# A change to a kernel

A Trainium2 kernel in Tile for eight cores. Each change is traced through the code before it is run; then its result is given, and at the end why.

## The inputs

From the reference program:

~~~python
kernel_name = 'mk_seq_preln_d2_jaxref_r8_01507e'
~~~

The reference program's inputs, by name, type and shape, before any split over the cores:

~~~text
L0_attn_x: bfloat16 [4, 512, 256]
L0_attn_Wq: bfloat16 [256, 2048]
L0_attn_bq: bfloat16 [2048]
L0_attn_Wk: bfloat16 [256, 2048]
L0_attn_bk: bfloat16 [2048]
L0_attn_Wv: bfloat16 [256, 2048]
L0_attn_bv: bfloat16 [2048]
L0_attn_Wo: bfloat16 [2048, 256]
L0_attn_bo: bfloat16 [256]
L0_ffn_w_router: bfloat16 [256, 8]
L0_ffn_w_fc: bfloat16 [8, 256, 256]
L0_ffn_w_proj: bfloat16 [8, 256, 256]
L1_attn_w_qkv: bfloat16 [256, 768]
L1_attn_w_out: bfloat16 [256, 256]
L1_ffn_gate_w: bfloat16 [256, 16]
L1_ffn_w1: bfloat16 [16, 256, 176]
L1_ffn_w3: bfloat16 [16, 256, 176]
L1_ffn_w2: bfloat16 [16, 176, 256]
~~~

## The kernel

This version passes the check below.

~~~python
from concourse import bass, mybir
from concourse.libnrt import CoreAddress, get_dma_mask_from_physical, logical_to_physical_core_id
BF = mybir.dt.bfloat16
F16 = mybir.dt.float16
F32 = mybir.dt.float32
ET = mybir.EngineType
AF = mybir.ActivationFunctionType
ALU = mybir.AluOpType
P = 128
AB = ("core_a", "core_b")
def input_shard_spec():
    return {
        "L0_attn_x": (AB, None, None),
        "L0_attn_Wk": (None, "hbm"),
        "L0_attn_bk": ("hbm",),
        "L0_attn_Wv": (None, "hbm"),
        "L0_attn_bv": ("hbm",),
        "L0_attn_Wo": ("hbm", None),
        "L1_attn_w_out": ("hbm", None),
    }
def route(arm, rank):
    base = arm.logical - arm.logical % 8
    me = logical_to_physical_core_id(arm.logical, 0)
    to = logical_to_physical_core_id(base + rank, 0)
    addr = CoreAddress.from_physical(to)
    return dict(pid=addr.pnc, routing_id=addr.rid, dma_engine_mask=get_dma_mask_from_physical(me, to))
class Kernel:
    def __init__(self, tc, ins, out):
        self.tc, self.nc, self.ins, self.out = tc, tc.nc, ins, out
    def run(self):
        tc = self.tc
        with (
            tc.sbuf_pool(name="const", bufs=1) as const,
            tc.sbuf_pool(name="work", bufs=2) as work,
            tc.psum_pool(name="psum", bufs=1) as psum,
        ):
            self.const, self.work, self.psum = const, work, psum
            with tc.manual_schedule():
                self.body()
    def ps(self, tag="p", dt=F32):
        n = {"a": 2, "p": 3, "o": 2, "t": 1}[tag]
        return self.psum.tile([P, 512 if dt == F32 else 1024], dt, name="ps_" + tag, tag=tag, bufs=n)
    def loads(self):
        nc, const, ins = self.nc, self.const, self.ins
        self.half = half = nc.partition_id() % 2
        c = lambda name, shape, dt=BF: const.tile(shape, dt, name=name)
        x = ins["L0_attn_x"]
        self.x_all = x_all = c("x_all", [P, 4, 256])
        xr = x[0].rearrange("(a p) c -> p a c", p=P)
        for a in range(2):
            nc.sync.dma_start(out=x_all[:, 2 * a:2 * a + 2, :], in_=xr[:, 2 * a:2 * a + 2, :])
        self.brow = brow = c("brow", [32, P])
        nc.scalar.dma_start(out=brow[0:16, :], in_=ins["L0_attn_bq"][:].rearrange("(s p) -> s p", p=P))
        nc.scalar.dma_start(out=brow[16:24, :], in_=ins["L0_attn_bk"][:].rearrange("(s p) -> s p", p=P))
        nc.scalar.dma_start(out=brow[24:32, :], in_=ins["L0_attn_bv"][:].rearrange("(s p) -> s p", p=P))
        self.wk = wk = c("wk", [P, 2, 1024])
        self.wv = wv = c("wv", [P, 2, 1024])
        self.wq = wq = c("wq", [P, 2, 2048])
        wqr = ins["L0_attn_Wq"][:, :].rearrange("(k p) n -> p k n", p=P)
        nc.sync.dma_start(out=wk[:], in_=ins["L0_attn_Wk"][:, :].rearrange("(k p) n -> p k n", p=P))
        for i in range(2):
            nc.sync.dma_start(out=wq[:, :, i * 1024:(i + 1) * 1024], in_=wqr[:, :, i * 1024:(i + 1) * 1024])
        nc.sync.dma_start(out=wv[:], in_=ins["L0_attn_Wv"][:, :].rearrange("(k p) n -> p k n", p=P))
        self.bo = bo = c("bo", [P, 256])
        nc.sync.dma_start(out=bo[:], in_=ins["L0_attn_bo"][:].unsqueeze(0).to_broadcast([P, 256]))
        self.wo = wo = c("wo", [P, 8, 256])
        nc.sync.dma_start(out=wo[:], in_=ins["L0_attn_Wo"][:, :].rearrange("(h p) n -> p h n", p=P))
        wr0b = c("wr0b", [P, 2, 8])
        nc.sync.dma_start(out=wr0b[:], in_=ins["L0_ffn_w_router"][:, :].rearrange("(k p) e -> p k e", p=P))
        wr1b = c("wr1b", [P, 2, 16])
        nc.sync.dma_start(out=wr1b[:], in_=ins["L1_ffn_gate_w"][:, :].rearrange("(k p) e -> p k e", p=P))
        self.wrb = {"wr0": wr0b, "wr1": wr1b}
        self.wfc = wfc = c("wfc", [P, 8, 2, 256])
        self.wpj = wpj = c("wpj", [P, 8, 2, 256])
        for e in range(0, 8, 4):
            nc.sync.dma_start(out=wfc[:, e:e + 4], in_=ins["L0_ffn_w_fc"][e:e + 4].rearrange("e (k p) d -> p e k d", p=P))
            nc.sync.dma_start(out=wpj[:, e:e + 4], in_=ins["L0_ffn_w_proj"][e:e + 4].rearrange("e (k p) d -> p e k d", p=P))
        self.wqkv = wqkv = c("wqkv", [P, 2, 3, P])
        w1src = ins["L1_attn_w_qkv"][:, :].rearrange("(k p) n -> p k n", p=P)
        for j in range(3):
            nc.sync.dma_start(out=wqkv[:, :, j, :], in_=w1src[:, :, bass.ds(half * 128 + j * 256, 128)])
        self.wout = wout = c("wout", [P, 256])
        nc.sync.dma_start(out=wout[:], in_=ins["L1_attn_w_out"][:, :])
        self.w1 = w1 = c("w1", [P, 2, 16, 176])
        self.w3 = w3 = c("w3", [P, 2, 16, 176])
        self.w2 = w2 = c("w2", [P, 22, 256])
        self.load_w13(0)
    def load_w13(self, part):
        nc, ins = self.nc, self.ins
        e = 8 * part
        if part:
            for w in (self.w1, self.w3):
                nc.gpsimd.memset(w[:, :, e, 0:1], 0.0)
        for k in range(2):
            for w, n in ((self.w1, "L1_ffn_w1"), (self.w3, "L1_ffn_w3")):
                nc.sync.dma_start(out=w[:, k, e:e + 8, :], in_=ins[n][e:e + 8].rearrange("e (k p) d -> k p e d", p=P)[k])
    def load_w2(self):
        nc, const, ins, w2 = self.nc, self.const, self.ins, self.w2
        nc.gpsimd.memset(w2[:, 0:22:11, 0:1], 0.0)
        w2r = ins["L1_ffn_w2"][:, :, :].rearrange("e i c -> (e i) c").rearrange("(g n t) c -> g n t c", g=2, t=11)
        for G in range(2):
            nc.sync.dma_start(out=w2[:, 11 * G:11 * G + 11, :], in_=w2r[G])
    def consts(self):
        nc, const = self.nc, self.const
        c = lambda name, shape, dt=BF: const.tile(shape, dt, name=name)
        nc.scalar.preload_act_table_set("exp_and_others")
        g = nc.gpsimd
        self.mhalf = mhalf = c("mhalf", [P, 4], F32)
        g.memset(mhalf[:], -0.5)
        self.ident = ident = c("ident", [P, P], F16)
        self.identb = identb = c("identb", [32, 32], BF)
        self.ident32 = ident32 = c("ident32", [P, P], F32)
        for t, n in ((ident, P), (identb, 32), (ident32, P)):
            g.memset(t[:], 1.0)
            g.affine_select(out=t[:], in_=t[:], pattern=[[-1, n]], compare_op=ALU.is_equal, fill=0.0, base=0, channel_multiplier=1)
        self.v = v = c("v", [P, 4, 8, 130], F16)
        g.memset(v[:, :, :, 128:130], 1.0)
        self.v1 = v1 = c("v1", [P, 4, 8, 18], F16)
        g.memset(v1[:], 1.0)
        self.warm = warm = c("warm", [P, 512], BF)
        g.memset(warm[:], 0.0)
    def late_consts(self):
        nc, const, g = self.nc, self.const, self.nc.gpsimd
        c = lambda name, shape, dt=BF: const.tile(shape, dt, name=name)
        self.sel = sel = c("sel", [16, 2 * P], F16)
        g.memset(sel[:], 0.5)
        g.affine_select(out=sel[:], in_=sel[:], pattern=[[1, 2 * P]], compare_op=ALU.is_ge, fill=0.0, base=0, channel_multiplier=-16)
        g.affine_select(out=sel[:], in_=sel[:], pattern=[[-1, 2 * P]], compare_op=ALU.is_ge, fill=0.0, base=15, channel_multiplier=16)
        self.xb = xb = c("xb", [P, 2, 256], F32)
        for j in range(2):
            g.tensor_tensor(out=xb[:, j:j + 1, :], in0=self.x_all[:, bass.ds(self.half + 2 * j, 1), :], in1=self.bo[:].unsqueeze(1), op=ALU.add)
    def stats(self, src, n=1):
        nc, work = self.nc, self.work
        n = len(src)
        st = work.tile([P, n, 6], F32, name="st", tag="st%d" % n)
        mv = work.tile([P, n, 2], F32, name="mv", tag="mv%d" % n)
        rs = work.tile([P, n], F32, name="rs", tag="rs%d" % n)
        for b in range(n):
            nc.vector.bn_stats(out=st[:, b, :], in_=src[b])
            nc.vector.bn_aggr(out=mv[:, b, :], in_=st[:, b, :])
        nc.vector.tensor_scalar(out=rs[:], in0=mv[:, :, 1], scalar1=1e-5, scalar2=None, op0=ALU.add)
        nc.gpsimd.tensor_tensor(out=rs[:], in0=rs[:], in1=self.mhalf[:, 0:n], op=ALU.pow)
        return mv, rs
    def norm(self, out, src, mv, rs, b=0):
        self.nc.vector.tensor_scalar(out=out, in0=src, scalar1=mv[:, b, 0:1], scalar2=rs[:, b:b + 1], op0=ALU.subtract, op1=ALU.mult)
    def send(self, dst, src_of, sem):
        tc, cc = self.tc, self.cc
        for arm in tc.SwitchCoreId([ET.Pool], n=128):
            r = arm.logical % 8
            cc.remote_dma(dst, src_of(1 - r % 2), remote_sem=sem, **route(arm, r ^ 1))
        cc.wait_inc(sem, 16, acquire=[dst])
    def start(self):
        nc, const, work = self.nc, self.const, self.work
        x_all = self.x_all
        for i in range(14):
            pw = self.ps("p")
            nc.tensor.matmul(pw[:], lhsT=self.warm[:, 0:P], rhs=self.warm[:], start=True, stop=True)
        mv, rs = self.stats([x_all[:, b, :] for b in range(4)])
        xn = const.tile([P, 4, 256], F16, name="xn0")
        for b in range(4):
            self.norm(xn[:, b, :], x_all[:, b, :], mv, rs, b)
        pb = self.ps("t", BF)
        nc.tensor.transpose(pb[:, 0:32], self.brow[:], self.identb[:])
        self.bT = bT = const.tile([P, 32], F32, name="bT")
        nc.scalar.copy(bT[:], pb[:, 0:32])
        self.xT = xT = const.tile([P, 2, 512], F16, name="xT")
        for k in range(2):
            pt = self.ps("o", F16)
            for b in range(4):
                nc.tensor.transpose(pt[:, b * P:(b + 1) * P], xn[:, b, k * P:(k + 1) * P], self.ident[:])
            (nc.vector.tensor_copy if k == 0 else nc.scalar.copy)(xT[:, k, :], pt[:, 0:512])
        self.xq = xq = const.tile([P, 2, 256], F16, name="xq")
        nc.vector.tensor_copy(xq[:], xT[:, :, bass.ds(self.half * 256, 256)])
        self.kT = const.tile([P, 8, 512], F16, name="kT")
        self.qT = const.tile([P, 8, 512], F16, name="qT")
        for h in range(0, 8, 2):
            self.proj_k(h, 0)
        qv = self.qT[:].rearrange("p h (t s) -> p h t s", s=16)
        for sp in range(8):
            ps = self.ps(("p", "a", "o")[sp % 3])
            for i in range(2):
                s = 2 * sp + i
                for k in range(2):
                    nc.tensor.matmul(ps[:, i * 256:(i + 1) * 256], lhsT=self.wq[:, k, s * P:(s + 1) * P], rhs=xq[:, k, :], start=k == 0, stop=k == 1)
            for i in range(2):
                s = 2 * sp + i
                src = ps[:, i * 256:(i + 1) * 256].rearrange("p (h t) -> p h t", h=8)
                if i == 0:
                    nc.vector.tensor_scalar(out=qv[:, :, :, s], in0=src, scalar1=bT[:, s:s + 1], scalar2=None, op0=ALU.add)
                else:
                    nc.scalar.activation(qv[:, :, :, s], src, AF.Identity, bias=bT[:, s:s + 1])
        for n in range(2):
            for tb in range(2):
                self.proj_v(tb, n)
    def proj_k(self, h, j):
        nc = self.nc
        ps = self.ps("p")
        tok = slice(j * 256, (j + 1) * 256)
        for i in range(2):
            for k in range(2):
                nc.tensor.matmul(ps[:, i * 256:(i + 1) * 256], lhsT=self.wk[:, k, (h + i) * P:(h + i + 1) * P], rhs=self.xT[:, k, tok], start=k == 0, stop=k == 1)
        nc.vector.tensor_scalar(out=self.kT[:, h, tok], in0=ps[:, 0:256], scalar1=self.bT[:, 16 + h:17 + h], scalar2=None, op0=ALU.add)
        nc.scalar.activation(self.kT[:, h + 1, tok], ps[:, 256:512], AF.Identity, bias=self.bT[:, 17 + h:18 + h])
    def proj_v(self, tb, n):
        nc = self.nc
        ps = self.ps("p")
        for k in range(2):
            nc.tensor.matmul(ps[:], lhsT=self.xT[:, k, tb * P:(tb + 1) * P], rhs=self.wv[:, k, n * 512:(n + 1) * 512], start=k == 0, stop=k == 1)
        dst = self.v[:, tb, n * 4:(n + 1) * 4, 0:128]
        src = ps[:].rearrange("p (h d) -> p h d", h=4)
        (nc.vector.tensor_copy if tb % 2 == 0 else nc.scalar.copy)(dst, src)
    COLS = (((0, 0, 0, 256), (1, 128, 256, 128)), ((0, 0, 0, 256), (1, 0, 256, 256), (2, 0, 512, 256), (3, 128, 768, 128)))
    def exps(self, j, mm, scale):
        nc, work = self.nc, self.work
        pt = work.tile([P, 896], BF, name="pT", tag="pT", bufs=6)
        cols = self.COLS[j]
        for g in range(0, len(cols), 2):
            ps = self.ps("a")
            c0 = cols[g][2]
            c = 0
            for kb, q0, off, n in cols[g:g + 2]:
                mm(ps[:, off - c0:off - c0 + n], kb, j * 256 + q0, n)
                c += n
            nc.scalar.activation(pt[:, c0:c0 + c], ps[:, 0:c], AF.Exp, scale=scale)
        d0 = 512 * j
        d = pt[:].rearrange("p (a b) -> p a b", b=P)[:, 4 * j:4 * j + 3:2, :]
        nc.gpsimd.affine_select(out=d, in_=d, pattern=[[0, 2], [1, P]], compare_op=ALU.is_ge, fill=0.0, base=0, channel_multiplier=-1)
        return pt
    def pcol(self, j, kb, qb):
        for b, q0, off, n in self.COLS[j]:
            if b == kb and qb * P >= q0:
                return off + qb * P - q0
        return None
    def att0(self, j):
        nc, const, work = self.nc, self.const, self.work
        outT = self.outT[j] = const.tile([P, 8, 256], F16, name="outT%d" % j)
        rec = const.tile([P, 8, 2], F32, name="rec0%d" % j)
        scale = 1.0 / float(P) ** 0.5
        pts, ons = {}, {}
        def s(h):
            def mm(out, kb, q0, n):
                nc.tensor.matmul(out, lhsT=self.kT[:, h, kb * P:(kb + 1) * P], rhs=self.qT[:, h, q0:q0 + n], start=True, stop=True)
            pts[h] = self.exps(j, mm, scale)
        def av(h):
            po = self.ps("o")
            pv = po[:, 0:258].rearrange("p (q d) -> p q d", q=2)
            for qb in range(2):
                kbs = [kb for kb in range(4) if self.pcol(j, kb, qb) is not None]
                for kb in kbs:
                    c = self.pcol(j, kb, qb)
                    nc.tensor.matmul(pv[:, qb, :], lhsT=pts[h][:, c:c + P], rhs=self.v[:, kb, h, 0:129], start=kb == 0, stop=kb == kbs[-1])
            nc.vector.reciprocal(rec[:, h, :], pv[:, :, 128])
            on = work.tile([P, 2, P], F16, name="on", tag="on", bufs=2)
            nc.vector.tensor_tensor(out=on[:], in0=pv[:, :, 0:128], in1=rec[:, h, :].unsqueeze(2).to_broadcast([P, 2, P]), op=ALU.mult)
            ons[h] = on
        def t(h):
            pt = self.ps("t", F16)
            for qb in range(2):
                nc.tensor.transpose(pt[:, qb * P:(qb + 1) * P], ons[h][:, qb, :], self.ident[:])
            nc.scalar.activation(outT[:, h, :], pt[:, 0:256], AF.Identity, bias=self.bT[:, 24 + h:25 + h])
        s(0)
        for h in range(8):
            if h + 1 < 8:
                s(h + 1)
            if j == 0:
                if h % 2 == 0:
                    self.proj_k(h, 1)
                else:
                    self.proj_v(2 + (h // 2) % 2, h // 4)
            av(h)
            if h:
                t(h - 1)
            yield 1.1, 0.0
        t(7)
        yield 0.15, 0.4
    def wo_stage(self, j):
        nc, const, work = self.nc, self.const, self.work
        outT = self.outT[j]
        part = const.tile([P, 2, 256], F32, name="part0%d" % j)
        ps = self.ps("p")
        for i in range(2):
            for h in range(8):
                nc.tensor.matmul(ps[:, i * 256:(i + 1) * 256], lhsT=outT[:, h, i * P:(i + 1) * P], rhs=self.wo[:, h, :], start=h == 0, stop=h == 7)
        nc.scalar.copy(part[:, 0, :], ps[:, 0:256])
        nc.vector.tensor_copy(part[:, 1, :], ps[:, 256:512])
        yield from self.reduce(part, self.xb[:, j:j + 1, :], self.r0[j], self.s_r0[j], "x2", j)
    def reduce(self, part, resid, rbuf, sem, name, j):
        nc, const = self.nc, self.const
        self.send(rbuf[:], lambda o: part[:, o, :], sem)
        if name == "x2" and j == 0:
            self.load_w13(1)
            self.load_w2()
        t = const.tile([P, 1, 256], F32, name=name + "t%d" % j)
        nc.vector.tensor_tensor(out=t[:], in0=part[:, bass.ds(self.half, 1), :], in1=resid, op=ALU.add)
        yield (2.1 if name == "x2" else 0.0), 2.2
        xo = const.tile([P, 256], F32, name=name + "_%d" % j)
        nc.vector.tensor_tensor(out=xo[:], in0=t[:, 0, :], in1=rbuf[:], op=ALU.add)
        self.xcur[j] = xo
        self.lnst[j] = self.stats([xo[:]])
        yield 0.0, 2.0
    def ln_router(self, j, wr, E, pick):
        nc, work = self.nc, self.work
        xo = self.xcur[j]
        mv, rs = self.lnst[j]
        xn = work.tile([P, 256], F32, name="xn32", tag="xn32")
        self.norm(xn[:], xo[:], mv, rs)
        yield 0.0, 0.5
        pt = self.ps("t")
        for k in range(2):
            nc.tensor.transpose(pt[:, k * P:(k + 1) * P], xn[:, pick(k)], self.ident32[:])
        xT = work.tile([P, 2, P], F16, name="xT16", tag="xT16")
        xT32 = work.tile([P, 2, P], F32, name="xT32", tag="xT32")
        nc.scalar.copy(xT[:].rearrange("p k t -> p (k t)"), pt[:, 0:256])
        nc.vector.tensor_copy(xT32[:].rearrange("p k t -> p (k t)"), pt[:, 0:256])
        self.xTc[j] = xT
        yield 0.3, 0.7
        ps = self.ps("t")
        for k in range(2):
            nc.tensor.matmul(ps[:, 0:E], lhsT=xT32[:, k, :], rhs=wr[:, k, :], start=k == 0, stop=k == 1)
        tile = lambda n, w=E: work.tile([P, w], F32, name=n, tag=n + str(E))
        lg, m8, rep, nm, den, ex, w = tile("lg"), tile("m8", 8), tile("rep"), tile("nm", 1), tile("den", 1), tile("ex"), tile("wtok")
        v = nc.vector
        v.tensor_copy(lg[:], ps[:, 0:E])
        v.max(out=m8[:], in_=lg[:])
        v.tensor_scalar(out=nm[:], in0=m8[:, 0:1], scalar1=-1.0, scalar2=None, op0=ALU.mult)
        nc.scalar.activation(ex[:], lg[:], AF.Exp, bias=nm[:])
        nc.scalar.activation(den[:], m8[:, 1:2], AF.Exp, bias=nm[:])
        v.memset(m8[:, 2:8], 3.0e38)
        v.match_replace(out=rep[:], in_to_replace=m8[:], in_values=lg[:], imm_value=-3.0e38)
        v.tensor_tensor(out=rep[:], in0=rep[:], in1=lg[:], op=ALU.not_equal)
        v.tensor_scalar(out=den[:], in0=den[:], scalar1=1.0, scalar2=None, op0=ALU.add)
        v.reciprocal(den[:], den[:])
        v.scalar_tensor_tensor(out=w[:], in0=ex[:], scalar=den[:], in1=rep[:], op0=ALU.mult, op1=ALU.mult)
        self.wtok[j] = w
    def ffn0(self, j):
        nc, work, const = self.nc, self.work, self.const
        yield from self.ln_router(j, self.wr[0], 8, lambda k: slice(k * P, (k + 1) * P))
        xT, w = self.xTc[j], self.wtok[j]
        hs = {}
        self.acc = self.xcur[j]
        def up(e):
            ph = self.ps("p")
            for i in range(2):
                for d in range(2):
                    c = (2 * i + d) * P
                    for k in range(2):
                        nc.tensor.matmul(ph[:, c:c + P], lhsT=self.wfc[:, e + i, k, d * P:(d + 1) * P], rhs=xT[:, k, :], start=k == 0, stop=k == 1)
            r = work.tile([P, 512], BF, name="r", tag="r")
            nc.scalar.activation(r[:], ph[:], AF.Relu)
            h = work.tile([P, 2, 2, P], BF, name="h", tag="h")
            nc.vector.tensor_tensor(out=h[:].rearrange("p i d t -> p (i d t)"), in0=r[:], in1=r[:], op=ALU.mult)
            hs[e] = h
        def down(e):
            py = self.ps("p")
            for i in range(2):
                for d in range(2):
                    nc.tensor.matmul(py[:, i * 256:(i + 1) * 256], lhsT=hs[e][:, i, d, :], rhs=self.wpj[:, e + i, d, :], start=d == 0, stop=d == 1)
            for i in range(2):
                last = e + i == 7
                nxt = (const if last else work).tile([P, 256], F32, name="x3_%d" % j if last else "acc", **({} if last else dict(tag="acc")))
                nc.vector.scalar_tensor_tensor(out=nxt[:], in0=py[:, i * 256:(i + 1) * 256], scalar=w[:, e + i:e + i + 1], in1=self.acc[:], op0=ALU.mult, op1=ALU.add)
                self.acc = nxt
        up(0)
        yield 0.8, 1.0
        for e in range(0, 8, 2):
            if e + 2 < 8:
                up(e + 2)
            down(e)
            yield 1.1, 0.2
        self.xcur[j] = self.acc
        self.lnst[j] = self.stats([self.acc[:]])
        yield 0.0, 2.4
    def l1_setup(self):
        nc, const = self.nc, self.const
        self.q1 = const.tile([P, 2, 512], F16, name="q1")
        self.k1 = const.tile([P, 512], F16, name="k1")
        self.wqe = wqe = const.tile([P, 2, 2, P], BF, name="wqe")
        nc.gpsimd.memset(wqe[:], 0.0)
        for eo in range(2):
            for k in range(2):
                pick = lambda t: t.rearrange("p (c i d) -> p c i d", c=4, i=2)[:, :, eo, :]
                nc.gpsimd.tensor_copy(pick(wqe[:, k, eo, :]), pick(self.wqkv[:, k, 0, :]))
    def qkv1(self, j, xt, hh):
        nc = self.nc
        ps = self.ps("p")
        for eo in range(2):
            for k in range(2):
                nc.tensor.matmul(ps[:, eo * P:(eo + 1) * P], lhsT=self.wqe[:, k, eo, :], rhs=xt[:, k, :], start=k == 0, stop=k == 1)
        for k in range(2):
            nc.tensor.matmul(ps[:, 256:384], lhsT=self.wqkv[:, k, 1, :], rhs=xt[:, k, :], start=k == 0, stop=k == 1)
        for k in range(2):
            nc.tensor.matmul(ps[:, 384:512], lhsT=xt[:, k, :], rhs=self.wqkv[:, k, 2, :], start=k == 0, stop=k == 1)
        tok = bass.ds(hh * P + j * 256, P)
        nc.vector.tensor_copy(self.q1[:, :, tok], ps[:, 0:256].rearrange("p (e t) -> p e t", e=2))
        nc.scalar.copy(self.k1[:, tok], ps[:, 256:384])
        nc.vector.tensor_copy(self.v1[:, bass.ds(hh + 2 * j, 1), :, 0:16], ps[:, 384:512].rearrange("p (o h d) -> p o h d", o=1, h=8))
    def att1(self, j):
        nc, const, work = self.nc, self.const, self.work
        mv, rs = self.lnst[j]
        xo = self.xcur[j]
        xn = work.tile([P, 256], F16, name="xn16", tag="xn16")
        self.norm(xn[:], xo[:], mv, rs)
        yield 0.0, 0.5
        pt = self.ps("t", F16)
        for k in range(2):
            nc.tensor.transpose(pt[:, k * P:(k + 1) * P], xn[:, k * P:(k + 1) * P], self.ident[:])
        xT = const.tile([P, 2, P], F16, name="xT1%d" % j)
        nc.scalar.copy(xT[:].rearrange("p k t -> p (k t)"), pt[:, 0:256])
        self.send(self.xoth[j][:], lambda o: xT[:], self.s_x[j])
        yield 0.2, 0.6
        self.qkv1(j, xT, self.half)
        yield 0.6, 1.0
        self.qkv1(j, self.xoth[j], 1 - self.half)
        yield 0.6, 0.8
        po = self.ps("o")
        pv = po[:, 0:272].rearrange("p (q h d) -> p q h d", q=2, h=8)
        rec = const.tile([P, 2, 8], F32, name="rec1%d" % j)
        pts = {}
        def s(h):
            c, eo = h // 2, h % 2
            row = slice(32 * c, 32 * c + 32)
            def mm(out, kb, q0, n):
                nc.tensor.matmul(out, lhsT=self.k1[row, kb * P:(kb + 1) * P], rhs=self.q1[row, eo, q0:q0 + n], start=True, stop=True, tile_position=(32 * c, 0))
            pts[h] = self.exps(j, mm, 0.25)
        def av(h):
            for qb in range(2):
                kbs = [kb for kb in range(4) if self.pcol(j, kb, qb) is not None]
                for kb in kbs:
                    c = self.pcol(j, kb, qb)
                    nc.tensor.matmul(pv[:, qb, h, :], lhsT=pts[h][:, c:c + P], rhs=self.v1[:, kb, h, 0:17], start=kb == 0, stop=kb == kbs[-1])
        s(0)
        s(1)
        yield (0.4, 1.0)
        for h in range(8):
            if h + 2 < 8:
                s(h + 2)
            av(h)
            yield (0.7, 0.4) if j else (0.35, 0.2)
        nc.vector.reciprocal(rec[:], pv[:, :, :, 16])
        on = work.tile([P, 2, 8, 16], F16, name="on1", tag="on1")
        nc.vector.tensor_tensor(out=on[:], in0=pv[:, :, :, 0:16], in1=rec[:].unsqueeze(3).to_broadcast([P, 2, 8, 16]), op=ALU.mult)
        yield 0.0, 0.9
        pt = self.ps("t", F16)
        for qb in range(2):
            nc.tensor.transpose(pt[:, qb * P:(qb + 1) * P], on[:, qb, :, :].rearrange("p h d -> p (h d)"), self.ident[:])
        oT = work.tile([P, 256], F16, name="oT", tag="oT")
        nc.scalar.copy(oT[:], pt[:, 0:256])
        yield 0.15, 0.6
        part = const.tile([P, 2, 256], F32, name="part1%d" % j)
        ps = self.ps("p")
        for qb in range(2):
            nc.tensor.matmul(ps[:, qb * 256:(qb + 1) * 256], lhsT=oT[:, qb * P:(qb + 1) * P], rhs=self.wout[:], start=True, stop=True)
        nc.scalar.copy(part[:, 0, :], ps[:, 0:256])
        nc.vector.tensor_copy(part[:, 1, :], ps[:, 256:512])
        yield 0.3, 0.6
        yield from self.reduce(part, self.xcur[j][:].unsqueeze(1), self.r1[j], self.s_r1[j], "x4", j)
    def ffn1(self, j):
        nc, work, const = self.nc, self.work, self.const
        x4 = self.xcur[j]
        yield from self.ln_router(j, self.wr[1], 16, lambda k: slice(k * P, (k + 1) * P))
        xT, w = self.xTc[j], self.wtok[j]
        us, hs = {}, {}
        w1f, w3f = (t[:].rearrange("p k e d -> p k (e d)") for t in (self.w1, self.w3))
        WB = work.tile([P, 2, P], BF, name="WB", tag="WB")
        def up(i):
            m = 2 * i
            pg = self.ps(self.ffn1_tags[j][i % len(self.ffn1_tags[j])])
            for q, wt in ((0, w1f), (1, w3f)):
                for a in range(2):
                    c = (2 * q + a) * P
                    G, t = divmod(m + a, 11)
                    for k in range(2):
                        nc.tensor.matmul(pg[:, c:c + P], lhsT=wt[:, k, 1408 * G + t:1408 * G + 1408:11], rhs=xT[:, k, :], start=k == 0, stop=k == 1)
            us[i] = pg
        def act(i):
            pg = us[i]
            t = work.tile([P, 256], F32, name="th", tag="th", bufs=3)
            nc.scalar.activation(t[:], pg[:, 0:256], AF.Tanh, scale=0.5)
            uw = work.tile([P, 256], BF, name="uw", tag="uw", bufs=3)
            wb = WB[:] if i == 5 else WB[:, i // 6:i // 6 + 1, :].to_broadcast([P, 2, P])
            nc.vector.tensor_tensor(out=uw[:].rearrange("p (a t) -> p a t", a=2), in0=pg[:, 256:512].rearrange("p (a t) -> p a t", a=2), in1=wb, op=ALU.mult)
            s = work.tile([P, 256], BF, name="si", tag="si", bufs=3)
            nc.vector.scalar_tensor_tensor(out=s[:], in0=t[:], scalar=1.0, in1=pg[:, 0:256], op0=ALU.add, op1=ALU.mult)
            h = work.tile([P, 256], BF, name="hh", tag="hh", bufs=4)
            nc.gpsimd.tensor_tensor(out=h[:], in0=s[:], in1=uw[:], op=ALU.mult)
            hs[i] = h
        wb16 = work.tile([P, 16], F16, name="wb16")
        nc.vector.tensor_copy(wb16[:], w[:])
        up(0)
        yield 0.9, 1.6
        pw = self.ps("t", F16)
        nc.tensor.transpose(pw[0:16, 0:P], wb16[:], self.ident[:])
        wT = work.tile([16, P], F16, name="wT")
        nc.scalar.copy(wT[:], pw[0:16, 0:P])
        up(1)
        yield 0.6, 0.3
        pb = self.ps("p")
        for G in range(2):
            nc.tensor.matmul(pb[:, G * P:(G + 1) * P], lhsT=self.sel[:, G * P:(G + 1) * P], rhs=wT[:], start=True, stop=True)
        nc.scalar.copy(WB[:].rearrange("p g t -> p (g t)"), pb[:, 0:256])
        act(0)
        yield 0.2, 0.5
        act(1)
        py = self.ps("o")
        def down(i):
            for a in range(2):
                m = 2 * i + a
                nc.tensor.matmul(py[:, 0:256], lhsT=hs[i][:, a * P:(a + 1) * P], rhs=self.w2[:, m, :], start=m == 0, stop=m == 21)
        up(2)
        yield 0.55, 0.5
        for i in range(2, 11):
            if i + 1 < 11:
                up(i + 1)
            act(i)
            down(i - 2)
            yield 1.1, 0.2
        down(9)
        yield 0.3, 0.3
        down(10)
        x5 = const.tile([P, 256], BF, name="x5_%d" % j)
        nc.vector.tensor_tensor(out=x5[:], in0=py[:, 0:256], in1=x4[:], op=ALU.add)
        inc = self.cc.remote_dma_broadcast_einops(self.gat[j][:], x5[:], remote_sem=self.s_g[j], repeat="R p f -> S p R f")
        self.cc.wait_inc(self.s_g[j], inc, acquire=[self.gat[j][:]])
        yield 0.3, 4.0
        for q, eng in ((0, nc.sync), (1, nc.scalar if j else nc.sync)):
            dst = self.out[2 * q:2 * q + 2, j * 256:(j + 1) * 256, :].rearrange("b (f p) c -> p b f c", p=P)
            src = self.gat[j][:, 4 * q:4 * q + 4, :].rearrange("p (b f) c -> p b f c", b=2)
            for b in range(2):
                eng.dma_start(out=dst[:, b], in_=src[:, b])
        yield 0.0, 0.0
    def body(self):
        nc, tc, const = self.nc, self.tc, self.const
        self.xcur, self.lnst, self.xTc, self.wtok, self.outT = {}, {}, {}, {}, {}
        self.ffn1_tags = (("p",), ("p", "a"))
        self.loads()
        self.consts()
        mk = lambda n, s, dt: [const.tile(s, dt, name="%s_%d" % (n, j)) for j in range(2)]
        self.r0, self.r1 = mk("r0", [P, 256], F32), mk("r1", [P, 256], F32)
        self.xoth = mk("xoth", [P, 2, P], F16)
        self.gat = mk("gat", [P, 8, 256], BF)
        bufs = [t[:] for ts in (self.r0, self.r1, self.xoth, self.gat) for t in ts]
        with tc.collective(replica_groups=[list(range(8))], shared_outs=bufs, sems=8) as cc:
            self.cc = cc
            s = cc.sems
            self.s_r0, self.s_x, self.s_r1, self.s_g = s[0:2], s[2:4], s[4:6], s[6:8]
            self.start()
            self.late_consts()
            self.wr = []
            for n, e, key in (("wr0", 8, "L0_ffn_w_router"), ("wr1", 16, "L1_ffn_gate_w")):
                t = const.tile([P, 2, e], F32, name=n)
                nc.gpsimd.tensor_copy(t[:], self.wrb[n][:])
                self.wr.append(t)
            self.l1_setup()
            for _ in self.att0(0):
                pass
            A = self.stream_a()
            B = self.stream_b()
            self.drive([A, B])
    @staticmethod
    def drive(streams):
        now = 0.0
        ready = [0.0] * len(streams)
        live = set(range(len(streams)))
        while live:
            i = min(live, key=lambda k: (max(ready[k], now), ready[k], k))
            now = max(now, ready[i])
            try:
                cost, lat = next(streams[i])
                now += cost
                ready[i] = now + lat
            except StopIteration:
                live.discard(i)
    def stream_a(self):
        yield from self.wo_stage(0)
        yield from self.ffn0(0)
        yield from self.att1(0)
        yield from self.ffn1(0)
    def stream_b(self):
        yield from self.att0(1)
        yield from self.wo_stage(1)
        yield from self.ffn0(1)
        yield from self.att1(1)
        yield from self.ffn1(1)
def kernel(tc, ins, outs):
    Kernel(tc, ins, outs[0]).run()
~~~

## The check

Each version is built for the chip and then run in the instruction-level simulator with its race detector on. The run must end, and the outputs must be finite and agree with the reference within bounds. A version can fail by a data race, a semaphore race, a deadlock, NaN or inf, wrong values, a read of memory that it has not written, or a refusal by the build. The simulator fills memory that was never written with NaN and refuses most reads of bytes that still belong to an earlier tile. Tile gives a tile its slot at its first write; tiles of one tag take their slots in the order in which the code first writes them, while other ready work may be reordered; a deadlock over slots is found when the kernel is built. The race detector takes semaphore waits and drains, with what follows from them, as order. Queue order serves between TensorE's matmuls and transposes, except in the row-tile case below; on another engine it does not order a compute instruction's write after an earlier compute instruction's read, whatever the distance. It also counts as data races, when nothing orders them, two engines on one PSUM bank and 32-partition quadrant, reads included; two matmuls from different row tiles of one tiling mode into one bank and quadrant; and two Pool instructions in which different Q7 cores both read or both write the same 16 partitions, the cores being counted from each operand's start partition. A wait on an engine's compute instruction covers its earlier compute instructions. Most reads of SBUF or PSUM bytes last written under another tensor's name are refused, padding included.

## Change 1, to the kernel above

~~~diff
--- before.py
+++ after.py
@@ -38,7 +38,7 @@
             with tc.manual_schedule():
                 self.body()
     def ps(self, tag="p", dt=F32):
-        n = {"a": 2, "p": 3, "o": 2, "t": 1}[tag]
+        n = {"a": 3, "p": 2, "o": 2, "t": 1}[tag]
         return self.psum.tile([P, 512 if dt == F32 else 1024], dt, name="ps_" + tag, tag=tag, bufs=n)
     def loads(self):
         nc, const, ins = self.nc, self.const, self.ins
@@ -129,12 +129,12 @@
         self.xb = xb = c("xb", [P, 2, 256], F32)
         for j in range(2):
             g.tensor_tensor(out=xb[:, j:j + 1, :], in0=self.x_all[:, bass.ds(self.half + 2 * j, 1), :], in1=self.bo[:].unsqueeze(1), op=ALU.add)
-    def stats(self, src, n=1):
+    def stats(self, src, tag=""):
         nc, work = self.nc, self.work
         n = len(src)
-        st = work.tile([P, n, 6], F32, name="st", tag="st%d" % n)
-        mv = work.tile([P, n, 2], F32, name="mv", tag="mv%d" % n)
-        rs = work.tile([P, n], F32, name="rs", tag="rs%d" % n)
+        st = work.tile([P, n, 6], F32, name="st", tag="st%d%s" % (n, tag))
+        mv = work.tile([P, n, 2], F32, name="mv", tag="mv%d%s" % (n, tag))
+        rs = work.tile([P, n], F32, name="rs", tag="rs%d%s" % (n, tag))
         for b in range(n):
             nc.vector.bn_stats(out=st[:, b, :], in_=src[b])
             nc.vector.bn_aggr(out=mv[:, b, :], in_=st[:, b, :])
@@ -152,23 +152,25 @@
     def start(self):
         nc, const, work = self.nc, self.const, self.work
         x_all = self.x_all
-        for i in range(14):
+        for i in range(9):
             pw = self.ps("p")
             nc.tensor.matmul(pw[:], lhsT=self.warm[:, 0:P], rhs=self.warm[:], start=True, stop=True)
-        mv, rs = self.stats([x_all[:, b, :] for b in range(4)])
         xn = const.tile([P, 4, 256], F16, name="xn0")
-        for b in range(4):
-            self.norm(xn[:, b, :], x_all[:, b, :], mv, rs, b)
+        lns = [self.stats([x_all[:, 2 * g, :], x_all[:, 2 * g + 1, :]], "s%d" % g) for g in range(2)]
         pb = self.ps("t", BF)
         nc.tensor.transpose(pb[:, 0:32], self.brow[:], self.identb[:])
         self.bT = bT = const.tile([P, 32], F32, name="bT")
         nc.scalar.copy(bT[:], pb[:, 0:32])
         self.xT = xT = const.tile([P, 2, 512], F16, name="xT")
-        for k in range(2):
-            pt = self.ps("o", F16)
-            for b in range(4):
-                nc.tensor.transpose(pt[:, b * P:(b + 1) * P], xn[:, b, k * P:(k + 1) * P], self.ident[:])
-            (nc.vector.tensor_copy if k == 0 else nc.scalar.copy)(xT[:, k, :], pt[:, 0:512])
+        for g in range(2):
+            for b in range(2):
+                self.norm(xn[:, 2 * g + b, :], x_all[:, 2 * g + b, :], *lns[g], b)
+            for k in range(2):
+                pt = self.ps("o", F16)
+                for b in range(2 * g, 2 * g + 2):
+                    nc.tensor.transpose(pt[:, b * P:(b + 1) * P], xn[:, b, k * P:(k + 1) * P], self.ident[:])
+                sl = slice(g * 256, (g + 1) * 256)
+                (nc.vector.tensor_copy if k == 0 else nc.scalar.copy)(xT[:, k, sl], pt[:, sl])
         self.xq = xq = const.tile([P, 2, 256], F16, name="xq")
         nc.vector.tensor_copy(xq[:], xT[:, :, bass.ds(self.half * 256, 256)])
         self.kT = const.tile([P, 8, 512], F16, name="kT")
@@ -270,9 +272,9 @@
             av(h)
             if h:
                 t(h - 1)
-            yield 1.1, 0.0
+            yield 1.1, 0.0, True
         t(7)
-        yield 0.15, 0.4
+        yield 0.15, 0.4, True
     def wo_stage(self, j):
         nc, const, work = self.nc, self.const, self.work
         outT = self.outT[j]
@@ -292,19 +294,19 @@
             self.load_w2()
         t = const.tile([P, 1, 256], F32, name=name + "t%d" % j)
         nc.vector.tensor_tensor(out=t[:], in0=part[:, bass.ds(self.half, 1), :], in1=resid, op=ALU.add)
-        yield (2.1 if name == "x2" else 0.0), 2.2
+        yield (2.1 if name == "x2" else 0.0), 2.2, False
         xo = const.tile([P, 256], F32, name=name + "_%d" % j)
         nc.vector.tensor_tensor(out=xo[:], in0=t[:, 0, :], in1=rbuf[:], op=ALU.add)
         self.xcur[j] = xo
         self.lnst[j] = self.stats([xo[:]])
-        yield 0.0, 2.0
+        yield 0.0, 2.0, False
     def ln_router(self, j, wr, E, pick):
         nc, work = self.nc, self.work
         xo = self.xcur[j]
         mv, rs = self.lnst[j]
         xn = work.tile([P, 256], F32, name="xn32", tag="xn32")
         self.norm(xn[:], xo[:], mv, rs)
-        yield 0.0, 0.5
+        yield 0.0, 0.5, False
         pt = self.ps("t")
         for k in range(2):
             nc.tensor.transpose(pt[:, k * P:(k + 1) * P], xn[:, pick(k)], self.ident32[:])
@@ -313,7 +315,7 @@
         nc.scalar.copy(xT[:].rearrange("p k t -> p (k t)"), pt[:, 0:256])
         nc.vector.tensor_copy(xT32[:].rearrange("p k t -> p (k t)"), pt[:, 0:256])
         self.xTc[j] = xT
-        yield 0.3, 0.7
+        yield 0.3, 0.7, False
         ps = self.ps("t")
         for k in range(2):
             nc.tensor.matmul(ps[:, 0:E], lhsT=xT32[:, k, :], rhs=wr[:, k, :], start=k == 0, stop=k == 1)
@@ -337,7 +339,7 @@
         yield from self.ln_router(j, self.wr[0], 8, lambda k: slice(k * P, (k + 1) * P))
         xT, w = self.xTc[j], self.wtok[j]
         hs = {}
-        self.acc = self.xcur[j]
+        acc = [self.xcur[j]]
         def up(e):
             ph = self.ps("p")
             for i in range(2):
@@ -358,18 +360,18 @@
             for i in range(2):
                 last = e + i == 7
                 nxt = (const if last else work).tile([P, 256], F32, name="x3_%d" % j if last else "acc", **({} if last else dict(tag="acc")))
-                nc.vector.scalar_tensor_tensor(out=nxt[:], in0=py[:, i * 256:(i + 1) * 256], scalar=w[:, e + i:e + i + 1], in1=self.acc[:], op0=ALU.mult, op1=ALU.add)
-                self.acc = nxt
+                nc.vector.scalar_tensor_tensor(out=nxt[:], in0=py[:, i * 256:(i + 1) * 256], scalar=w[:, e + i:e + i + 1], in1=acc[0][:], op0=ALU.mult, op1=ALU.add)
+                acc[0] = nxt
         up(0)
-        yield 0.8, 1.0
+        yield 0.8, 1.0, True
         for e in range(0, 8, 2):
             if e + 2 < 8:
                 up(e + 2)
             down(e)
-            yield 1.1, 0.2
-        self.xcur[j] = self.acc
-        self.lnst[j] = self.stats([self.acc[:]])
-        yield 0.0, 2.4
+            yield 1.1, 0.2, True
+        self.xcur[j] = acc[0]
+        self.lnst[j] = self.stats([acc[0][:]])
+        yield 0.0, 2.4, False
     def l1_setup(self):
         nc, const = self.nc, self.const
         self.q1 = const.tile([P, 2, 512], F16, name="q1")
@@ -400,18 +402,18 @@
         xo = self.xcur[j]
         xn = work.tile([P, 256], F16, name="xn16", tag="xn16")
         self.norm(xn[:], xo[:], mv, rs)
-        yield 0.0, 0.5
+        yield 0.0, 0.5, False
         pt = self.ps("t", F16)
         for k in range(2):
             nc.tensor.transpose(pt[:, k * P:(k + 1) * P], xn[:, k * P:(k + 1) * P], self.ident[:])
         xT = const.tile([P, 2, P], F16, name="xT1%d" % j)
         nc.scalar.copy(xT[:].rearrange("p k t -> p (k t)"), pt[:, 0:256])
         self.send(self.xoth[j][:], lambda o: xT[:], self.s_x[j])
-        yield 0.2, 0.6
+        yield 0.2, 0.6, False
         self.qkv1(j, xT, self.half)
-        yield 0.6, 1.0
+        yield 0.6, 1.0, False
         self.qkv1(j, self.xoth[j], 1 - self.half)
-        yield 0.6, 0.8
+        yield 0.6, 0.8, False
         po = self.ps("o")
         pv = po[:, 0:272].rearrange("p (q h d) -> p q h d", q=2, h=8)
         rec = const.tile([P, 2, 8], F32, name="rec1%d" % j)
@@ -430,29 +432,29 @@
                     nc.tensor.matmul(pv[:, qb, h, :], lhsT=pts[h][:, c:c + P], rhs=self.v1[:, kb, h, 0:17], start=kb == 0, stop=kb == kbs[-1])
         s(0)
         s(1)
-        yield (0.4, 1.0)
+        yield 0.4, 0.6, False
         for h in range(8):
             if h + 2 < 8:
                 s(h + 2)
             av(h)
-            yield (0.7, 0.4) if j else (0.35, 0.2)
+            yield (0.55, 0.35, False) if j else (0.35, 0.2, False)
         nc.vector.reciprocal(rec[:], pv[:, :, :, 16])
         on = work.tile([P, 2, 8, 16], F16, name="on1", tag="on1")
         nc.vector.tensor_tensor(out=on[:], in0=pv[:, :, :, 0:16], in1=rec[:].unsqueeze(3).to_broadcast([P, 2, 8, 16]), op=ALU.mult)
-        yield 0.0, 0.9
+        yield 0.0, 0.9, False
         pt = self.ps("t", F16)
         for qb in range(2):
             nc.tensor.transpose(pt[:, qb * P:(qb + 1) * P], on[:, qb, :, :].rearrange("p h d -> p (h d)"), self.ident[:])
         oT = work.tile([P, 256], F16, name="oT", tag="oT")
         nc.scalar.copy(oT[:], pt[:, 0:256])
-        yield 0.15, 0.6
+        yield 0.15, 0.6, False
         part = const.tile([P, 2, 256], F32, name="part1%d" % j)
         ps = self.ps("p")
         for qb in range(2):
             nc.tensor.matmul(ps[:, qb * 256:(qb + 1) * 256], lhsT=oT[:, qb * P:(qb + 1) * P], rhs=self.wout[:], start=True, stop=True)
         nc.scalar.copy(part[:, 0, :], ps[:, 0:256])
         nc.vector.tensor_copy(part[:, 1, :], ps[:, 256:512])
-        yield 0.3, 0.6
+        yield 0.3, 0.6, False
         yield from self.reduce(part, self.xcur[j][:].unsqueeze(1), self.r1[j], self.s_r1[j], "x4", j)
     def ffn1(self, j):
         nc, work, const = self.nc, self.work, self.const
@@ -487,19 +489,19 @@
         wb16 = work.tile([P, 16], F16, name="wb16")
         nc.vector.tensor_copy(wb16[:], w[:])
         up(0)
-        yield 0.9, 1.6
+        yield 0.9, 1.6, False
         pw = self.ps("t", F16)
         nc.tensor.transpose(pw[0:16, 0:P], wb16[:], self.ident[:])
         wT = work.tile([16, P], F16, name="wT")
         nc.scalar.copy(wT[:], pw[0:16, 0:P])
-        up(1)
-        yield 0.6, 0.3
-        pb = self.ps("p")
+        yield 0.1, 0.3, False
+        pb = self.ps("t")
         for G in range(2):
             nc.tensor.matmul(pb[:, G * P:(G + 1) * P], lhsT=self.sel[:, G * P:(G + 1) * P], rhs=wT[:], start=True, stop=True)
         nc.scalar.copy(WB[:].rearrange("p g t -> p (g t)"), pb[:, 0:256])
         act(0)
-        yield 0.2, 0.5
+        up(1)
+        yield 0.7, 0.5, False
         act(1)
         py = self.ps("o")
         def down(i):
@@ -507,27 +509,27 @@
                 m = 2 * i + a
                 nc.tensor.matmul(py[:, 0:256], lhsT=hs[i][:, a * P:(a + 1) * P], rhs=self.w2[:, m, :], start=m == 0, stop=m == 21)
         up(2)
-        yield 0.55, 0.5
+        yield 0.55, 0.5, True
         for i in range(2, 11):
             if i + 1 < 11:
                 up(i + 1)
             act(i)
             down(i - 2)
-            yield 1.1, 0.2
+            yield 1.1, 0.2, True
         down(9)
-        yield 0.3, 0.3
+        yield 0.3, 0.3, False
         down(10)
         x5 = const.tile([P, 256], BF, name="x5_%d" % j)
         nc.vector.tensor_tensor(out=x5[:], in0=py[:, 0:256], in1=x4[:], op=ALU.add)
         inc = self.cc.remote_dma_broadcast_einops(self.gat[j][:], x5[:], remote_sem=self.s_g[j], repeat="R p f -> S p R f")
         self.cc.wait_inc(self.s_g[j], inc, acquire=[self.gat[j][:]])
-        yield 0.3, 4.0
+        yield 0.3, 4.0, False
         for q, eng in ((0, nc.sync), (1, nc.scalar if j else nc.sync)):
             dst = self.out[2 * q:2 * q + 2, j * 256:(j + 1) * 256, :].rearrange("b (f p) c -> p b f c", p=P)
             src = self.gat[j][:, 4 * q:4 * q + 4, :].rearrange("p (b f) c -> p b f c", b=2)
             for b in range(2):
                 eng.dma_start(out=dst[:, b], in_=src[:, b])
-        yield 0.0, 0.0
+        yield 0.0, 0.0, False
     def body(self):
         nc, tc, const = self.nc, self.tc, self.const
         self.xcur, self.lnst, self.xTc, self.wtok, self.outT = {}, {}, {}, {}, {}
@@ -559,13 +561,14 @@
     @staticmethod
     def drive(streams):
         now = 0.0
-        ready = [0.0] * len(streams)
-        live = set(range(len(streams)))
+        n = len(streams)
+        ready, heavy = [0.0] * n, [False] + [True] * (n - 1)
+        live = set(range(n))
         while live:
-            i = min(live, key=lambda k: (max(ready[k], now), ready[k], k))
+            i = min(live, key=lambda k: (max(ready[k], now), heavy[k], -k))
             now = max(now, ready[i])
             try:
-                cost, lat = next(streams[i])
+                cost, lat, heavy[i] = next(streams[i])
                 now += cost
                 ready[i] = now + lat
             except StopIteration:
~~~

### Trace

1. Hunks in order.
 - `ps`: tag "a" goes 2 to 3 banks, "p" 3 to 2; "o" 2, "t" 1.
 - `stats`: a tag suffix on `st`, `mv`, `rs`.
 - `start`: 9 warm matmuls; two LN groups of two blocks; `xT` filled in 256-column halves.
 - All generators yield a third value; some costs change.
 - `ffn0`: `self.acc` becomes the closure list `acc`.
 - `ffn1`: `up(1)` moves behind `act(0)`; `pb` moves from "p" to "t".
 - `drive`: new tie-break from the heavy flag and `-k`.

2. PSUM total: 3+2+2+1 = 8 banks of 2 KiB. An F32 tile has 512 columns and an F16 or BF tile 1024, so each is 2 KiB. It fits exactly.

3. `stats` and `start`. `stats([...], "s0")` gives n=2: `st` [128,2,6], `mv` [128,2,2], `rs` [128,2]; `self.mhalf[:, 0:n]` lies inside its 4 columns. The call `self.norm(out, src, *lns[g], b)` binds mv, rs, b. Both groups have tags of their own ("mv2s0", "mv2s1"), so neither waits on the other for a slot. `rs` is written by Vector, then Pool, then read by Vector: ordinary tracked dependencies.

4. Does any copy read unwritten PSUM? For g=0, transposes write columns 0:128 and 128:256, and `sl` is 0:256. For g=1, b=2,3 write 256:384 and 384:512, and `sl` is 256:512. Only written columns are copied. Each run is even and 4-byte aligned, so the 2-byte transpose writes land correctly. Four "o" tiles over two slots: each has its reader before the next reuse. `xT[:, k, sl]` covers all 512 columns before `xq` reads. Closed.

5. Yield arity: `cost, lat, heavy[i] = next(...)` needs three values everywhere. `att0` 2, `reduce` 2, `ln_router` 2, `ffn0` 3, every yield of `att1` (the conditional one gives triples on both arms) and every yield of `ffn1` have three. `att0(0)` is driven by a plain `for` with `pass`.

6. The order `drive` produces, as (finish time): A `wo_stage(0)` 2.1; B heads until 4.3; A's `x2` 4.3; A `up(0)` of `ffn0` 9.8; B `att0(1)` ends 12.15; B `wo_stage(1)` 15.35; A's last `down` 19.05; B's `ffn0` `up(0)` 22.05. So the "acc" tiles (2 bufs) of the two streams do not overlap: A's last goes into const `x3_0` first. The closure removes the shared name anyway.
 A `att1(0)` runs from 22.05, with `qkv1` ending near 26.45. B `s(0)` of `att1(1)` is at 36.85, later than all `k1`/`v1` writes of j=0.

7. "pT" with 6 bufs: A's heads run 29.4 to 33.4, B's 36.85 to 44.95. At most 3 live. "o": A's `po` ends near 34, B's starts near 38; A's `py` starts at 49.75 after B's `po` ended at 45.3. At most two later, when B's `py` begins near A's end.

8. Does "p" with two banks form a cycle in one stream? `ffn1(0)` takes "p" for every `up`. `up(0)` holds one; `pb` is now on "t", and `act(0)` reads tile 0 before `up(1)`. `act(1)` comes before `up(2)`. In the loop, i=2: `up(3)` with tile 2 live, two banks, then `act(2)` frees one. Last, i=9: tiles 9 and 10. It fits alone. Other stages' "p" tiles (`qkv1`, `wo_stage`, `ffn0`) have their readers right behind them and hold nothing over a yield.

9. Both streams in `ffn1`? Continuing: A's `up(0)` 44.4, B's `x4` send 48.15, A's i=2 at 49.75, i=7 at 56.35. B's `up(0)` then takes "p" at 57.25 and holds it over a yield of 1.6. A's i=8 follows at 58.35: `up(9)` wants a bank while A's tile 8 and B's tile 0 are live. Three tiles, two banks. Is it a deadlock?
 Tile 8's readers are in `act(8)`: Tanh on Scalar, two Vector ops. Their inputs are tile 8, `WB` (written long before) and rotating work tiles whose earlier readers are done. None needs `up(9)`. TensorE waits at `up(9)`, Scalar and Vector go on with `act(8)`, tile 8 is released and `up(9)` takes its bank. B's tile 0, which needs `pb` on TensorE, need not be released first. The same holds for i=9 and `up(10)`. No dependency cycle appears, provided the allocation lets later ready reads on other engines be placed before the blocked write, as the check's text describes. If the manual order were strictly serial over all engines, it would be a build deadlock; this is the risk.

10. The "hh" tag, 4 bufs: B's `act(0)` at 61.65 comes with A's 9 and 10 live: three. B's `act(1)` at 62.7 comes after A's `down(9)`: A10, B0, B1, three. In the A-only loop, i-2, i-1, i: three. "th", "uw", "si" are consumed at once.

11. The "t" bank in `ffn1`: `pw` is written, copied to `wT`, then the step yields; `pb` waits for that copy. `WB` is copied by Scalar from columns 0:256, both written by the two `sel` matmuls. `act(0)` on Vector reads `WB` after. The other stream's "t" tiles also have readers directly behind them.

12. Held work tiles: "mv1"/"rs1" 2 bufs. A at 19.25 read at 22.05, B at 17.75 read at 19.75: two live. "xT16" and "WB": one per stream in `ffn1`. Row-tiled score matmuls on "a": a reused bank waits for its Exp read, so different row tiles do not meet in a bank. PSUM engines on one bank stay ordered by tile dependencies.

13. Collectives: each core executes the same host-side order, each semaphore belongs to one exchange, and receive buffers are const and distinct per j. Reordering does not mix increments.

14. Forecast: a pass. The riskiest access is `up(9)` of stream A at three live "p" tiles; it is closed by `act(i)` reading tile 8 on Scalar and Vector without needing `up(9)`. The residual doubt is a slot deadlock at build.

Verdict before the run: it passes the check (chance of passing: 73 in 100).

### Result

The version passed the check.

## Why change 1 passed

A near version deadlocked:

~~~text
concourse.bass_interp.DeadlockException: Deadlock detected!
Tile ps_p_2264 (needed by I-2265, InstMatmult from kernel.py::475) is waiting for a slot of tag 'p' of pool 'psum' (bufs=2); all of that tag's slots are held by ps_p_2209, ps_p_2231.
If the tiles on a line above must be live at the same time, raise bufs= for their tag or give some of them another tag.
Core 0, ins I-2266, InstMatmult from kernel.py::475 deadlocked waiting for instruction I-2265, InstMatmult from kernel.py::475 to start in instruction I-2266
Core 0, ins I-2267, InstMatmult from kernel.py::475 deadlocked waiting for instruction I-2266, InstMatmult from kernel.py::475 to start in instruction I-2267
[cut]
~~~

From that version to this one:

~~~diff
--- before.py
+++ after.py
@@ -340,5 +340,5 @@
         xT, w = self.xTc[j], self.wtok[j]
         hs = {}
-        self.acc = self.xcur[j]
+        acc = [self.xcur[j]]
         def up(e):
             ph = self.ps("p")
@@ -361,6 +361,6 @@
                 last = e + i == 7
                 nxt = (const if last else work).tile([P, 256], F32, name="x3_%d" % j if last else "acc", **({} if last else dict(tag="acc")))
-                nc.vector.scalar_tensor_tensor(out=nxt[:], in0=py[:, i * 256:(i + 1) * 256], scalar=w[:, e + i:e + i + 1], in1=self.acc[:], op0=ALU.mult, op1=ALU.add)
-                self.acc = nxt
+                nc.vector.scalar_tensor_tensor(out=nxt[:], in0=py[:, i * 256:(i + 1) * 256], scalar=w[:, e + i:e + i + 1], in1=acc[0][:], op0=ALU.mult, op1=ALU.add)
+                acc[0] = nxt
         up(0)
         yield 0.8, 1.0, True
@@ -370,6 +370,6 @@
             down(e)
             yield 1.1, 0.2, True
-        self.xcur[j] = self.acc
-        self.lnst[j] = self.stats([self.acc[:]])
+        self.xcur[j] = acc[0]
+        self.lnst[j] = self.stats([acc[0][:]])
         yield 0.0, 2.4, False
     def l1_setup(self):
@@ -495,12 +495,12 @@
         wT = work.tile([16, P], F16, name="wT")
         nc.scalar.copy(wT[:], pw[0:16, 0:P])
-        up(1)
-        yield 0.6, 0.3, False
-        pb = self.ps("p")
+        yield 0.1, 0.3, False
+        pb = self.ps("t")
         for G in range(2):
             nc.tensor.matmul(pb[:, G * P:(G + 1) * P], lhsT=self.sel[:, G * P:(G + 1) * P], rhs=wT[:], start=True, stop=True)
         nc.scalar.copy(WB[:].rearrange("p g t -> p (g t)"), pb[:, 0:256])
         act(0)
-        yield 0.2, 0.5, False
+        up(1)
+        yield 0.7, 0.5, False
         act(1)
         py = self.ps("o")
@@ -563,5 +563,5 @@
         now = 0.0
         n = len(streams)
-        ready, heavy = [0.0] * n, [True] * n
+        ready, heavy = [0.0] * n, [False] + [True] * (n - 1)
         live = set(range(n))
         while live:
~~~

The easiest place to break was tag "p", cut from 3 slots to 2 while `ffn1` holds up-projection tiles. Each such tile is freed only by `act`, whose Vector product reads `WB`, and `WB` is filled from `pb`.

The near version had `up(1)`, then `pb = self.ps("p")`, then `act(0)`. Stream A, whose tag list is `("p",)`, therefore needed tiles 0, 1 and `pb` in two slots, and tile 0 could not leave without `pb`. That cycle follows from the code alone. The old three slots had covered these three tiles.

The message shows both slots held and a third "p" tile wanted by the matmul of `up` itself, not by the `sel` matmul. A recount of the near driver's order gives A's `up(0)` ending at 50.9, A's `up(1)` at 53.1 and then B's `up(0)`, ahead of A's `pb`. So A's tiles 0 and 1 hold the slots, and B's `up(0)` waits for one on TensorE with A's `pb` queued behind it. The near `heavy = [True] * n` starts stream B first and brings the streams closer. The message does not print which streams own `ps_p_2209` and `ps_p_2231`; their owner comes from that recount.

Here `pb = self.ps("t")` and `act(0)` before `up(1)` let tile 0 drain without another "p" slot. At `up(9)`, with A's tile 8 and B's tile 0 live, `act(8)` on Scalar and Vector frees a slot. The rule (a slot returns only after its tile's readers) comes from the message together with the code. The near build gave no program.

On a chip. No chip run of this version is shown, and a pass in the simulator leaves that open.

The trace in hindsight. Steps 8, 9 and 11 decided it. Recounting `drive` gives the trace's times again: A's `up(0)` ends at 44.4, i=7 at 56.35, B's `up(0)` at 57.25, A's i=8 at 58.35, B's `act(0)` at 61.65. Three "p" tiles do meet at `up(9)`. Step 9's release of tile 8 rested on a guess, "provided the allocation lets later ready reads on other engines be placed before the blocked write"; the pass settles that doubt and step 14's. Step 6 is right that the "acc" tiles do not overlap here. By a recount of the near version's start order (not run), B enters `ffn0` before A's downs end, so its shared `self.acc` would mix the streams; the list `acc` excludes that.

To carry over. When a PSUM tag loses a slot in interleaved streams, follow each held tile to its releasing reader and check that nothing this reader needs, such as a broadcast weight tile, first asks for a slot of the same tag. Recount which tiles of both streams are live whenever the driver's order changes.
